# Moving most of the last step's (z − 1)·h products from the vector engine to GpSimd, and reordering the closing transposes

A Trainium2 kernel in raw Bass, reviewed for correctness before it was run.

## The reference

~~~python
import numpy as np
import jax
import jax.numpy as jnp
def _softmax(x, axis=-1):
    return jax.nn.softmax(x, axis=axis)
def _gelu(x):
    return jax.nn.gelu(x, approximate=True)
def _silu(x):
    return jax.nn.silu(x)
def _sigmoid(x):
    return jax.nn.sigmoid(x)
def _layernorm(x, axis=-1, eps=1e-5):
    m = jnp.mean(x, axis=axis, keepdims=True)
    v = jnp.var(x, axis=axis, keepdims=True)
    return (x - m) / jnp.sqrt(v + eps)
def _scatter_add(tgt, idx, src, axis=0):
    return tgt.at[idx].add(src)
def _segment_sum(src, seg, n):
    return jax.ops.segment_sum(src, seg, n)
kernel_name = 'mk_adj_preln_d2_adj_128_8f1b4a'
def setup_inputs(seed: int = 0):
    np.random.seed(seed)
    _w = jnp.asarray
    def _rec_inputs():
        import jax
        import jax.numpy as jnp
        _gk = jax.random.key(seed)
        x = 7.22e-05 + 1 * jax.random.normal(jax.random.fold_in(_gk, 1), (16, 1024, 128), jnp.float32)
        _a = jax.random.bernoulli(jax.random.fold_in(_gk, 2), 0.015625, (1024, 1024))
        _a = jnp.logical_or(_a, jnp.eye(1024, dtype=bool))
        _af = _a.astype(jnp.float32)
        _af = _af * jax.random.uniform(jax.random.fold_in(_gk, 3), (1024, 1024), jnp.float32, 0.05, 1)
        adj = _af
        return x, adj
    x, adj = _rec_inputs()
    def _L0_gnn_setup():
        import jax, jax.numpy as jnp
        import numpy as np
        B, N, C_IN, C_OUT = (8, 8192, 128, 128)
        key = jax.random.key(seed)
        k1, k2, k3, k4 = jax.random.split(key, 4)
        stdv = 1.0 / np.sqrt(C_OUT)
        X = jax.random.normal(k1, (B, N, C_IN), dtype=jnp.float32)
        adj = jax.random.uniform(k2, (N, N), dtype=jnp.float32)
        weight = jax.random.uniform(k3, (C_IN, C_OUT), minval=-stdv, maxval=stdv, dtype=jnp.float32)
        bias = jax.random.uniform(k4, (C_OUT,), minval=-stdv, maxval=stdv, dtype=jnp.float32)
        return {'X': X, 'adj': adj, 'weight': weight, 'bias': bias}
    _L0_gnn_all = _L0_gnn_setup()
    _L0_gnn_in = {k: v for k, v in _L0_gnn_all.items() if k in ('weight', 'bias', )}
    del _L0_gnn_all
    def _L1_gnn_setup():
        import jax, jax.numpy as jnp
        import numpy as np
        B, N, D = (32, 1024, 128)
        TIME_STEP = 5
        key = jax.random.key(seed)
        ks = jax.random.split(key, 12)
        s2 = 1.0 / np.sqrt(2 * D)
        s1 = 1.0 / np.sqrt(D)
        return {'input': jax.random.normal(ks[0], (B, N, D), jnp.float32), 'in_matrix': jax.random.uniform(ks[1], (N, N), jnp.float32), 'out_matrix': jax.random.uniform(ks[2], (N, N), jnp.float32), 'w3_w': jax.random.normal(ks[3], (D, 2 * D), jnp.float32) * s2, 'w3_b': jnp.zeros((D,), jnp.float32), 'u3_w': jax.random.normal(ks[4], (D, D), jnp.float32) * s1, 'u3_b': jnp.zeros((D,), jnp.float32), 'w4_w': jax.random.normal(ks[5], (D, 2 * D), jnp.float32) * s2, 'w4_b': jnp.zeros((D,), jnp.float32), 'w5_w': jax.random.normal(ks[6], (D, 2 * D), jnp.float32) * s2, 'w5_b': jnp.zeros((D,), jnp.float32), 'u5_w': jax.random.normal(ks[7], (D, D), jnp.float32) * s1, 'u5_b': jnp.zeros((D,), jnp.float32), 'time_step': TIME_STEP}
    _L1_gnn_all = _L1_gnn_setup()
    _L1_gnn_in = {k: v for k, v in _L1_gnn_all.items() if k in ('w3_w', 'w3_b', 'u3_w', 'u3_b', 'w4_w', 'w4_b', 'w5_w', 'w5_b', 'u5_w', 'u5_b', )}
    del _L1_gnn_all
    return {
        "x": x,
        "adj": adj,
        "L0_gnn_weight": _L0_gnn_in["weight"],
        "L0_gnn_bias": _L0_gnn_in["bias"],
        "L1_gnn_w3_w": _L1_gnn_in["w3_w"],
        "L1_gnn_w3_b": _L1_gnn_in["w3_b"],
        "L1_gnn_u3_w": _L1_gnn_in["u3_w"],
        "L1_gnn_u3_b": _L1_gnn_in["u3_b"],
        "L1_gnn_w4_w": _L1_gnn_in["w4_w"],
        "L1_gnn_w4_b": _L1_gnn_in["w4_b"],
        "L1_gnn_w5_w": _L1_gnn_in["w5_w"],
        "L1_gnn_w5_b": _L1_gnn_in["w5_b"],
        "L1_gnn_u5_w": _L1_gnn_in["u5_w"],
        "L1_gnn_u5_b": _L1_gnn_in["u5_b"],
    }
def reference(x, adj, L0_gnn_weight, L0_gnn_bias, L1_gnn_w3_w, L1_gnn_w3_b, L1_gnn_u3_w, L1_gnn_u3_b, L1_gnn_w4_w, L1_gnn_w4_b, L1_gnn_w5_w, L1_gnn_w5_b, L1_gnn_u5_w, L1_gnn_u5_b):
    import jax
    import jax.numpy as jnp
    def _L0_gnn_ref(X, adj, weight, bias):
        import jax, jax.numpy as jnp
        import numpy as np
        B, N, C_IN, C_OUT = (8, 8192, 128, 128)
        support = jnp.einsum('bnc,co->bno', X, weight)
        out = jnp.einsum('nm,bmo->bno', adj, support)
        return out + bias
    def _L1_gnn_ref(input, in_matrix, out_matrix, w3_w, w3_b, u3_w, u3_b, w4_w, w4_b, w5_w, w5_b, u5_w, u5_b, time_step):
        import jax, jax.numpy as jnp
        import numpy as np
        B, N, D = (32, 1024, 128)
        TIME_STEP = 5
        def step(h, _):
            m_in = jnp.einsum('nm,bmd->bnd', in_matrix, h)
            m_out = jnp.einsum('nm,bmd->bnd', out_matrix, h)
            av = jnp.concatenate([m_in, m_out], axis=-1)
            u3 = h @ u3_w.T + u3_b
            z = jax.nn.sigmoid(av @ w3_w.T + w3_b + u3)
            r = jax.nn.sigmoid(av @ w4_w.T + w4_b + u3)
            hv = jnp.tanh(av @ w5_w.T + w5_b + (r * h @ u5_w.T + u5_b))
            h = (1.0 - z) * h + z * hv
            return (h, None)
        h, _ = jax.lax.scan(step, input, None, length=time_step)
        return h
    h = jnp.maximum(_layernorm(x, axis=-1), 0.0)
    x = x + _L0_gnn_ref(h, adj, L0_gnn_weight, L0_gnn_bias)
    h = jnp.maximum(_layernorm(x, axis=-1), 0.0)
    x = x + _L1_gnn_ref(h, adj, adj, L1_gnn_w3_w, L1_gnn_w3_b, L1_gnn_u3_w, L1_gnn_u3_b, L1_gnn_w4_w, L1_gnn_w4_b, L1_gnn_w5_w, L1_gnn_w5_b, L1_gnn_u5_w, L1_gnn_u5_b, 5)
    return x
_drawn_inputs = setup_inputs
def setup_inputs(seed=0):
    import zlib
    import numpy as np
    out = dict(_drawn_inputs(seed))
    spreads = {'L1_gnn_w3_b': (0.0, 0.1),
     'L1_gnn_u3_b': (0.0, 0.1),
     'L1_gnn_w4_b': (0.0, 0.8),
     'L1_gnn_w5_b': (0.0, 0.1),
     'L1_gnn_u5_b': (0.0, 0.1)}
    factors = {}
    for name, (base, spread) in spreads.items():
        noise = np.random.default_rng([zlib.crc32(name.encode()), seed]).standard_normal(out[name].shape)
        drawn = base * np.exp(spread * noise) if base else spread * noise
        out[name] = jnp.asarray(drawn.astype(out[name].dtype))
    for name, factor in factors.items():
        out[name] = (out[name] * factor).astype(out[name].dtype)
    return out
~~~

## The kernel before

This version passed the check below.

Parts that the change does not touch are left out, as marked.

~~~python
import concourse.bass as bass
from concourse import mybir
from contextlib import ExitStack
def gnn_kernel(nc, x, adj, w0, b0, w3, b3, u3, c3, w4, b4, w5, b5, u5, c5, out):
    F32 = mybir.dt.float32
    F16 = mybir.dt.float16
    I32 = mybir.dt.int32
    ACT = mybir.ActivationFunctionType
    ALU = mybir.AluOpType
    BATCHES, NODES, D = x.shape
    P = 128
    BLOCKS = NODES // P
    HALF = NODES // 2
    HB = BLOCKS // 2
    GROUPS = BATCHES // 4
    STEPS = 5
    END = STEPS - 1
    ROUNDS = 2 + 2 * STEPS
    EPS = 1e-5
    K_A0, K_S1, K_S2, K_A1, K_S3, K_B1, K_S4 = range(7)
    KS = 7
    STEP_ORDER = (K_A0, K_S1, K_S2, K_A1, K_S3, K_B1, K_S4)
    LAYER_ORDER = (K_A0, K_S1, K_S2, K_S3, K_A1, K_B1, K_S4)
    FIRST_ORDER = (K_A0, K_A1, K_S1, K_S2, K_S3, K_B1, K_S4)
    K_Y12 = KS
    DIRECT = ((0, K_A0, K_A1), (2, K_A0, K_A1), (3, K_Y12, K_S4), (1, K_Y12, K_S4))
    DIRECT_RANK = {0: 0, 2: 1, 3: 2, 1: 3}
    PLACE = {K_A0: 0, K_A1: 1, K_B1: 3, K_S2: 4, K_S4: 5, K_S3: 6, K_S1: 7}
    QUARTERS = (0, 3, 2, 1)
    POS = {0: 0, 3: 1, 2: 2, 1: 3}
    SIDES = (slice(0, 4, 3), slice(1, 3))
    SCALE16 = 1024.0
    TOP_EXP = 12
    M_SCALE = 2.0 ** -21
    M_EXP = 10 - 21
    EXP_UNIT = float(1 << 23)
    LEAST_EXP = 37.0
    NEWTON_STEPS = 3
    MOMENT_OPS = 6 + 4 * NEWTON_STEPS
    OPENING_OPS = 5 + 3 * NEWTON_STEPS
    RSQRT_GUESS = float(0x5F3759DF)
# ... lines 42 to 45 left out
    with ctx:
        def sb(name, shape, dt=F32):
            return ctx.enter_context(nc.sbuf_tensor(name, shape, dt))
        def two(name, shape, dt=F32):
            return [sb(f"{name}_{s}", shape, dt) for s in range(2)]
        def bank(name):
            return ctx.enter_context(nc.psum_tensor(name, [P, HALF], F32))
        def sem(name):
            return ctx.enter_context(nc.semaphore(name))
# ... lines 55 to 74 left out
        GATES, CAND = range(2)
# ... lines 76 to 79 left out
        w_scale = sb("w_scale", [P, 2])
        w_inv = sb("w_inv", [P, 2])
        BZ, BR, BV = range(3)
        bias_in = sb("bias_in", [P, 5])
        bias = sb("bias", [P, 3])
        b0_rows = sb("b0_rows", [P, D])
        h16_hi = two("h16_hi", [P, 4, HALF], F16)
        h16_lo = two("h16_lo", [P, 4, HALF], F16)
        s16 = sb("s16", [P, 2, 4, HALF], F16)
        s16_hi, s16_lo = s16[:, 0, :, :], s16[:, 1, :, :]
        t2_rows = s16[:, :, :, :].rearrange("p s q n -> p (s q n)").bitcast(F32).rearrange(
            "p (b q k) -> p b q k", b=HB, k=HB)
        nx_hi = sb("nx_hi", [P, 8, HB, D], F16)
        nx_lo = sb("nx_lo", [P, 8, HB, D], F16)
        ny_hi = sb("ny_hi", [P, 8, HB, D], F16)
        ny_lo = sb("ny_lo", [P, 8, HB, D], F16)
        n16_hi = [s16_hi.rearrange("p q (b d) -> p q b d", b=HB), ny_hi]
        n16_lo = [s16_lo.rearrange("p q (b d) -> p q b d", b=HB), ny_lo]
        END_PLACE = ((0, 1, 2, 3), (0, 4, 2, 7))
        END_PARTS = ((slice(0, 2), slice(2, 4)), (slice(0, 8, 4), slice(2, 8, 5)))
        xr = [sb(f"xr{k}", [P, 2 * BLOCKS, D])[:, :, :] for k in range(3)]
        xr.append(area[:, 3, :, :].rearrange("p q n -> p (q n)").rearrange("p (b d) -> p b d", d=D))
        ysc = sb("ysc", [P, 2 * BLOCKS, D])
        m_hi = sb("m_hi", [P, 4, HALF], F16)
        m_lo = sb("m_lo", [P, 4, HALF], F16)
        rh = sb("rh", [P, 4, HALF])
        m_sum = rh
        cand = rh
        y12 = [rh[:, 2 * half:2 * half + 2, :].rearrange("p q n -> p (q n)").bitcast(F16).rearrange(
            "p (b n) -> p b n", b=HB) for half in range(2)]
        rh_hi = sb("rh_hi", [P, 4, HALF], F16)
        rh_lo = sb("rh_lo", [P, 4, HALF], F16)
        w_raw, w_in = (half[:, :, :].rearrange("p q n -> p (q n)").bitcast(F32)[:, 0:6 * D].rearrange(
            "p (k d) -> p k d", d=D) for half in (rh_hi, rh_lo))
        stats = two("stats", [P, 2 * BLOCKS, 6])
        mean = two("mean", [P, 2 * BLOCKS])
        gap = two("gap", [P, 2 * BLOCKS])
# ... lines 117 to 123 left out
        U_BANK = {0: ps_u[0], 3: ps_u[1], 2: ps_u[2], 1: ps_u[0]}
        V_BANK = {0: ps_v[0], 3: ps_v[1], 2: ps_v[0], 1: ps_v[1]}
        L_BANK = {0: ps_v[0], 3: ps_v[1], 2: ps_u[0], 1: ps_u[1]}
        END_BANK = {0: ps_u[0], 3: ps_u[1], 2: ps_u[2], 1: ps_a}
        ps_adj = ps_u + ps_v
        P_BANK = {K_A0: ps_a, K_S1: ps_c, K_S2: ps_a, K_A1: ps_b, K_S3: ps_a, K_B1: ps_a, K_S4: ps_c}
        OPENS = (K_A0, K_S1, K_A1)
# ... lines 131 to 153 left out
        x_loaded = [sem(f"x_loaded{k}") for k in range(4)]
        stored = [sem(f"stored{k}") for k in range(4)]
        turn_asked = sem("turn_asked")
        turned_hi = [sem(f"turned_hi{k}") for k in range(KS)]
        turned_lo = [sem(f"turned_lo{k}") for k in range(KS)]
        end_hi_in = [sem(f"end_hi_in{k}") for k in range(2)]
        end_lo_in = [sem(f"end_lo_in{k}") for k in range(2)]
        first_in = [[sem(f"first_in{s}{k}") for k in range(2)] for s in range(2)]
        prod_done = sem("prod_done")
        r_done = sem("r_done")
        z_done = sem("z_done")
        v_done = sem("v_done")
        l0_done = sem("l0_done")
        end_done = sem("end_done")
        minus_done = sem("minus_done")
        last_hi_in = [sem(f"last_hi_in{q}") for q in range(4)]
        last_lo_in = [sem(f"last_lo_in{q}") for q in range(4)]
        last_part_done = sem("last_part_done")
        kept_done = sem("kept_done")
        moved_done = sem("moved_done")
        last_h_done = sem("last_h_done")
        evac_done = sem("evac_done")
        m_hi_done = sem("m_hi_done")
        h16_hi_done = sem("h16_hi_done")
        s16_hi_done = sem("s16_hi_done")
        r_ready = sem("r_ready")
        z_ready = sem("z_ready")
        rh_hi_done = sem("rh_hi_done")
        cand_ready = sem("cand_ready")
        y_ready = [sem(f"y_ready{layer}") for layer in range(2)]
        n_hi_done = [sem(f"n_hi_done{layer}") for layer in range(2)]
        y_late_done = sem("y_late_done")
        y_late_op = sem("y_late_op")
        c_done = sem("c_done")
        m_lo_done = sem("m_lo_done")
        h16_lo_done = sem("h16_lo_done")
        s_done = sem("s_done")
        s16_lo_done = sem("s16_lo_done")
        rh_done = sem("rh_done")
        rh_lo_done = sem("rh_lo_done")
        diff_done = sem("diff_done")
# ... lines 195 to 214 left out
        T_ROWS = {K_A0: A11, K_A1: A12, K_Y12: A21, K_S4: A22, K_S1: A11, K_S2: t2_rows, K_S3: A21, K_B1: A12}
        T_ORDER = (K_A0, K_A1, K_Y12, K_S4, K_S1, K_S2, K_S3, K_B1)
        def t_block(half, k):
            return y12[half] if k == K_Y12 else (t_hi, t_lo)[half][:, k, :, :]
        T_RANK = {k: n for n, k in enumerate(T_ORDER)}
        T_SUMMED = {K_S1: 1, K_S2: 2, K_S3: 3, K_B1: 4}
        def all_rounds(layer, step):
            layer(0, 0)
            layer(0, 1)
            for p in range(GROUPS):
                for t in range(END):
                    step(p, t, 0)
                    step(p, t, 1)
                if p + 1 < GROUPS:
                    layer(p + 1, 0)
                step(p, END, 0)
                if p + 1 < GROUPS:
                    layer(p + 1, 1)
                step(p, END, 1)
        def final(p):
            return p == GROUPS - 1
        def layer_before(p, t, slot):
            if slot == 0 and t == 0 and p == 0:
                return 0, 1
            if t == END and not final(p):
                return p + 1, slot
            return None
        def n_step(p, t, slot):
            return 2 * STEPS * p + 2 * t + slot
        def n_sum(p, t, slot):
# ... lines 245 to 267 left out
        def moments(e, p, layer, slot):
# ... lines 269 to 275 left out
            e.tensor_tensor(mean[slot][:, :], st[:, :, 1], st[:, :, 4], op=ALU.add)
            e.tensor_tensor(g[:, :], st[:, :, 1], st[:, :, 4], op=ALU.subtract)
            e.tensor_tensor(v[:, :], st[:, :, 2], st[:, :, 5], op=ALU.add).then_inc(op, 1)
            e.wait_ge(op, c + 1)
            e.tensor_tensor(g[:, :], g[:, :], g[:, :], op=ALU.mult)
            e.tensor_scalar(mean[slot][:, :], mean[slot][:, :], -0.5, None, ALU.mult)
            e.tensor_scalar(v[:, :], v[:, :], 1.0 / D, EPS, ALU.mult, ALU.add).then_inc(op, 1)
            wait_apart(2)
            e.tensor_scalar(g[:, :], g[:, :], 0.25, None, ALU.mult).then_inc(op, 1)
            e.wait_ge(op, c + 3)
            e.tensor_tensor(v[:, :], v[:, :], g[:, :], op=ALU.add).then_inc(op, 1)
            wait_apart(4)
            e.tensor_scalar(r[:, :].bitcast(I32), v[:, :].bitcast(I32), -0.5, RSQRT_GUESS, ALU.mult, ALU.add)
            e.tensor_scalar(g[:, :], v[:, :], 0.5, None, ALU.mult).then_inc(op, 1)
            for k in range(NEWTON_STEPS):
                last_by = SCALE16 if k == NEWTON_STEPS - 1 else 1.0
# ... lines 292 to 350 left out
        def _(sp):
# ... lines 352 to 407 left out
            def turn_first(p, slot):
# ... lines 409 to 413 left out
                for q in range(4):
                    for done, source, dest in ((n_hi_done[1], ny_hi if in_ny(p, slot) else nx_hi, h16_hi[slot]),
                                               (n_lo_done[1], ny_lo if in_ny(p, slot) else nx_lo, h16_lo[slot])):
                        sp.wait_ge(done, 4 * n + 1 + q // 2)
# ... lines 418 to 452 left out
            all_rounds(layer, step)
            n = n_layer(GROUPS - 1, 0)
            for k, batch in enumerate((1, 0)):
                sp.wait_ge(out_ready, 2 * n + 1 + k)
                sp.dma_start(out_dram[:, BATCHES - 4 + batch, :], xr[n % 4][:, BLOCKS * batch:BLOCKS * (batch + 1), :
                                                                            ].rearrange("p b d -> p (b d)")
                             ).then_inc(stored[n % 4], 16)
            n = n_layer(GROUPS - 1, 1)
            for q in QUARTERS:
                sp.wait_ge(out_ready, 2 * n + 1 + POS[q])
                sp.dma_start(out_dram[:, BATCHES - 2 + q // 2, (q % 2) * HB * D:(q % 2 + 1) * HB * D],
                             flat(quarter(xr[n % 4], q))).then_inc(stored[n % 4], 16)
            for k in range(4):
                sp.wait_ge(stored[k], 16 * (GROUPS // 2 + {n % 4: 3, (n - 1) % 4: 1}.get(k, 0)))
        @block.gpsimd
        def _(pool):
            pool.memset(ones[:, :], 1.0)
            pool.memset(ident[:, :], 0.0).then_inc(ident_done, 1)
            pool.wait_ge(ident_done, 1)
            pool.affine_select(out=ident[:, :], in_=ident[:, :], compare_op=ALU.not_equal, fill=1.0, base=0,
                               pattern=[[-1, P]], channel_multiplier=1).then_inc(ident_done, 1)
            def scale_weights():
                pool.wait_ge(top_ready, 1)
                pool.wait_ge(w_maxed, 1)
                nc.gpsimd.tensor_scalar(w_max[:, 3:5], w_max[:, 3:5], 1.0 / SCALE16, None, ALU.mult)
                nc.gpsimd.tensor_scalar(w_max[:, 0:3], w_max[:, 0:3], m_inv[:, :], 1.0, ALU.mult, ALU.mult
                                        ).then_inc(w_op, 1)
                pool.wait_ge(w_op, 1)
                nc.gpsimd.tensor_scalar(w_max[:, 1:2], w_max[:, 1:2], w_max[:, 0:1], None, ALU.max)
                nc.gpsimd.tensor_scalar(w_max[:, 2:3], w_max[:, 2:3], w_max[:, 4:5], None, ALU.max
                                        ).then_inc(w_op, 1)
                pool.wait_ge(w_op, 2)
                nc.gpsimd.tensor_scalar(w_max[:, 1:2], w_max[:, 1:2], w_max[:, 3:4], None, ALU.max).then_inc(w_op, 1)
                pool.wait_ge(w_op, 3)
                nc.gpsimd.tensor_scalar(w_exp[:, :], w_max[:, 1:3].bitcast(I32), 1.0 / EXP_UNIT, LEAST_EXP,
                                        ALU.mult, ALU.max).then_inc(w_op, 1)
                pool.wait_ge(w_op, 4)
                nc.gpsimd.tensor_scalar(w_scale[:, :].bitcast(I32), w_exp[:, :], -EXP_UNIT,
                                        (254 + TOP_EXP) * EXP_UNIT, ALU.mult, ALU.add)
                nc.gpsimd.tensor_scalar(w_inv[:, :].bitcast(I32), w_exp[:, :], EXP_UNIT, -TOP_EXP * EXP_UNIT,
                                        ALU.mult, ALU.add).then_inc(w_op, 1)
                pool.wait_ge(w_op, 5)
                for w, by, also in ((WZR, GATES, m_inv[:, :]), (WR, GATES, m_inv[:, :]), (WV, CAND, m_inv[:, :]),
                                    (UZR, GATES, 1.0 / SCALE16), (UV, CAND, 1.0 / SCALE16)):
                    last = nc.gpsimd.tensor_scalar(w_raw[:, w, :], w_raw[:, w, :], w_scale[:, by:by + 1], also,
                                                   ALU.mult, ALU.mult)
                last.then_inc(w_scaled, 1)
            def bias_x(p, slot):
                n = n_layer(p, slot)
                pool.wait_ge(b0_in, 16)
                pool.wait_ge(y_ready[0], 4 * n + 4)
                pool.dma_start(xr[n % 4], b0_rows[:, :].unsqueeze(1).to_broadcast([P, 2 * BLOCKS, D]),
                               accum_op=ALU.add).then_inc(x_biased[slot], 16)
            def normalise_late(slot):
                n = n_layer(0, slot)
                pool.wait_ge(moment_op[1], MOMENT_OPS * (n + 1))
                pool.wait_ge(n_lo_done[slot], 8 - 4 * slot)
                for b in range(2 * HB, 4 * HB):
                    last = nc.gpsimd.tensor_scalar(ysc[:, b, :], xr[n][:, b, :], rstd[slot][:, b:b + 1],
                                                   shift[slot][:, b:b + 1], ALU.mult, ALU.add)
                last.then_inc(y_late_op, 1)
                pool.wait_ge(y_late_op, slot + 1)
                nc.gpsimd.tensor_scalar(ysc[:, 2 * HB:4 * HB, :], ysc[:, 2 * HB:4 * HB, :], 0.0, None, ALU.max
                                        ).then_inc(y_late_done, 1)
            moments(pool, 0, 0, 0)
            bias_x(0, 0)
            moments(pool, 0, 0, 1)
            scale_weights()
            bias_x(0, 1)
            for slot in range(2):
                normalise_late(slot)
            pool.wait_ge(top_spread, 1)
            nc.gpsimd.tensor_scalar(minus_ident, ident[:, :], -1.0, None, ALU.mult).then_inc(minus_done, 1)
            for p in range(1, GROUPS):
                for slot in range(2):
                    moments(pool, p, 0, slot)
                for slot in range(2):
                    bias_x(p, slot)
                for slot in range(2):
                    moments(pool, p, 1, slot)
        @block.tensor
        def _(pe):
            pe.wait_ge(ident_done, 2)
            def transpose_rows(k, js=range(HB)):
                for j in js:
                    unit = HB * T_RANK[k] + j
                    if k in T_SUMMED:
                        pe.wait_ge(t_sum_done, T_SUMMED[k])
                    else:
                        pe.wait_ge(adj_in_done[j + (HB if k in (K_Y12, K_S4) else 0)], 16)
                    if unit >= len(ps_adj):
                        pe.wait_ge(t_hi_done, unit - len(ps_adj) + 1)
                        pe.wait_ge(t_lo_done, unit - len(ps_adj) + 1)
                    for i in range(HB):
                        last = nc.tensor.transpose(ps_adj[unit % len(ps_adj)][:, i * P:(i + 1) * P],
                                                   T_ROWS[k][:, j, :, i], ident[:, :])
                    last.then_inc(adjT_done, 1)
            def transpose_weights():
                pe.wait_ge(w_scaled, 1)
# ... lines 552 to 557 left out
            def block_product(k, a_hi, a_lo, js=range(HB)):
                opens, o = k in OPENS, P_BANK[k]
                for j in js:
                    for n, (a, b) in enumerate(((a_hi, t_hi), (a_hi, t_lo), (a_lo, t_hi))):
                        last = nc.tensor.matmul(o[:, :], a[:, PLACE[k], j, :], b[:, k, j, :],
                                                start=(opens and j == 0 and n == 0), stop=(j == HB - 1 and n == 2),
# ... lines 564 to 581 left out
            def direct_product(g, q):
# ... lines 583 to 587 left out
                batch = q // 2
                for half, k in enumerate(DIRECT[DIRECT_RANK[q]][1:]):
                    pe.wait_ge(t_hi_done, HB * (T_RANK[k] + 1))
                    pe.wait_ge(t_lo_done, HB * (T_RANK[k] + 1))
                    pe.wait_ge(n_hi_done[0], 4 * g + 2 * batch + 2)
                    pe.wait_ge(n_lo_done[0], 4 * g + 2 * batch + 2)
                    for j in range(HB):
                        for n, (a, b) in enumerate(((ny_hi, 0), (ny_hi, 1), (ny_lo, 0))):
                            last = nc.tensor.matmul(o[:, :], a[:, 4 * g + q - q % 2 + half, j, :],
                                                    t_block(b, k)[:, j, :], start=(half == 0 and j == 0 and n == 0),
# ... lines 598 to 601 left out
            def layer_product(p, slot, k, js=range(HB)):
                n = n_layer(p, slot)
                if js[0] == 0:
                    bank_free(g_layer(p, slot), k)
                    pe.wait_ge(n_hi_done[0], split_count(n, k))
                    pe.wait_ge(n_lo_done[0], split_count(n, k))
                block_product(k, ny_hi, ny_lo, js)
            def rest_of_layer(p, slot):
                layer_product(p, slot, K_S1)
# ... lines 611 to 616 left out
            def step_product(p, t, slot, k):
# ... lines 618 to 629 left out
                if t == 0 and in_ny(p, slot):
                    block_product(k, ny_hi, ny_lo)
                else:
                    block_product(k, nx_hi, nx_lo)
# ... lines 634 to 667 left out
            def layer(p, slot):
# ... lines 669 to 685 left out
                elif p == 0:
# ... lines 687 to 690 left out
                    pe.wait_ge(t_lo_done, HB * (T_RANK[K_S2] + 1))
                    for q in QUARTERS:
                        layer_out(0, 0, q)
                    direct_product(1, 2)
# ... lines 695 to 700 left out
                    pe.wait_ge(t_lo_done, (KS + 1) * HB)
                    for q in QUARTERS[:3]:
                        layer_out(0, 1, q)
                else:
                    s = n_step(p - 1, END, 0) if slot == 1 else n_step(p - 1, END - 1, 1)
                    layer_product(p, slot, K_A0)
                    v_product(s, 2)
                    v_product(s, 1)
                    rest_of_layer(p, slot)
            def step(p, t, slot):
                g, s, before = g_step(p, t, slot), n_step(p, t, slot), layer_before(p, t, slot)
                step_product(p, t, slot, K_A0)
                if before is None:
                    v_product(s - 1, 2)
                    v_product(s - 1, 1)
                else:
                    if s > 0:
                        pe.wait_ge(cand_ready, 4 * s)
                        pe.wait_ge(z_ready, 4 * s)
                    for q in QUARTERS[3:] if p == 0 and t == 0 else QUARTERS:
                        layer_out(*before, q)
                if order_of(p, t, slot) == FIRST_ORDER:
# ... lines 723 to 733 left out
                else:
                    pe.wait_ge(h16_lo_done, 2 * (s - 1))
                if before is not None:
                    pe.wait_ge(x1_ready, 4 * n_layer(*before) + 4)
                if s > 0:
                    pe.wait_ge(z_ready, 4 * s)
                u_product(slot, 0)
                u_product(slot, 3)
# ... lines 742 to 745 left out
                u_product(slot, 2)
                z_product(s, 0)
                r_product(g, 2)
                z_product(s, 3)
                pe.wait_ge(z_ready, 4 * s + 1)
                u_product(slot, 1)
                r_product(g, 1)
                v_product(s, 0)
                z_product(s, 2)
                v_product(s, 3)
                z_product(s, 1)
            all_rounds(layer, step)
            s = n_step(GROUPS - 1, END, 1)
            v_product(s, 2)
            v_product(s, 1)
            pe.wait_ge(z_ready, 4 * s + 4)
            pe.wait_ge(minus_done, 1)
            def turn_kept(q):
                pe.wait_ge(kept_done, POS[q] + 1)
                for k in range(HB):
                    c = slice(k * P, (k + 1) * P)
                    nc.tensor.matmul(END_BANK[q][:, c], h[1][:, q, c], minus_ident, start=(k == 0), stop=True,
                                     skip_group_check=(k > 0))
            def turn_moved(q):
                pe.wait_ge(moved_done, POS[q] + 1)
                for k in range(HB):
                    c = slice(k * P, (k + 1) * P)
                    last = nc.tensor.matmul(END_BANK[q][:, c], cand[:, q, c], ident[:, :], start=False,
                                            stop=True, skip_group_check=True)
                last.then_inc(end_done, 1)
            def turn_state(q):
                pe.wait_ge(last_h_done, POS[q] + 1)
                for k in range(HB):
                    c = slice(k * P, (k + 1) * P)
                    last = nc.tensor.transpose(END_BANK[q][:, c], cand[:, q, c], ident[:, :])
                last.then_inc(end_done, 1)
            turn_state(0)
            turn_kept(2)
            turn_state(3)
            turn_kept(1)
            turn_moved(2)
            turn_moved(1)
        @block.scalar
        def _(act):
            act.dma_start(w_raw[:, L0, :], w0).then_inc(w0_in, 16)
            nc.scalar.preload_act_table(ACT.Sigmoid)
            act.wait_ge(adj_in_done[HB - 1], 16)
            for n, w in enumerate((w3, w4, w5)):
                act.dma_start(w_in[:, 2 * n:2 * n + 2, :], w.rearrange("o (a c) -> o a c", a=2)
                              ).then_inc(weights_in, 16)
            for k, w in ((UZR, u3), (UV, u5)):
                act.dma_start(w_raw[:, k, :], w).then_inc(weights_in, 16)
            for n, v in enumerate((b3, c3, b4, b5, c5)):
                act.dma_start(bias_in[:, n:n + 1], v.rearrange("(d a) -> d a", a=1)).then_inc(biases_in, 16)
            act.dma_start(b0_rows[:, :], b0.partition_broadcast(P)).then_inc(b0_in, 16)
            def round_rows(k, js=range(HB)):
                for j in js:
                    unit = HB * T_RANK[k] + j
                    act.wait_ge(adjT_done, unit + 1)
# ... lines 805 to 835 left out
            def round_n(p, layer, slot, part):
                n, dest = n_layer(p, slot), nx_hi if layer == 1 and not in_ny(p, slot) else ny_hi
                rows4 = ysc[:, :, :].rearrange("p (q b) d -> p q (b d)", q=4)
                dest8 = dest[:, :, :, :].rearrange("p k b d -> p k (b d)")
# ... lines 840 to 895 left out
            def sigmoid_z(s, q):
# ... lines 897 to 900 left out
                nc.scalar.activation(z[:, q, :], U_BANK[q][:, :], ACT.Sigmoid, bias=bias[:, BZ:BZ + 1],
                                     scale=w_inv[:, GATES:GATES + 1]).then_inc(z_ready, 1)
            def round_rh(s, q):
                act.wait_ge(rh_done, 4 * s + POS[q] + 1)
                nc.scalar.activation(rh_hi[:, q, :], rh[:, q, :], ACT.Copy).then_inc(rh_hi_done, 1)
            def layer(p, slot):
# ... lines 907 to 1066 left out
        def _(dve):
# ... lines 1068 to 1154 left out
            def layer_sum(p, slot):
# ... lines 1156 to 1164 left out
                for k, q in enumerate(QUARTERS):
# ... lines 1166 to 1169 left out
                    if k > 0:
                        quarter_stats(QUARTERS[k - 1])
                quarter_stats(QUARTERS[3])
            def rest_n(p, layer, slot, part):
                n, hi, lo = n_layer(p, slot), *((nx_hi, nx_lo) if layer == 1 and not in_ny(p, slot) else (ny_hi, ny_lo))
                rows4 = ysc[:, :, :].rearrange("p (q b) d -> p q (b d)", q=4)
                hi8 = hi[:, :, :, :].rearrange("p k b d -> p k (b d)")
# ... lines 1177 to 1199 left out
            def first_h(p, slot, parts=range(2)):
                for k in parts:
                    part = (slice(None), slice(2 * k, 2 * k + 2), slice(None))
                    dve.wait_ge(first_in[slot][k], 4 * 16 * (p + 1))
                    nc.vector.tensor_add(h[slot][part], h16_hi[slot][part], h16_lo[slot][part]
# ... lines 1205 to 1210 left out
            def rest_m(g, q):
# ... lines 1212 to 1215 left out
                nc.vector.scalar_tensor_tensor(out=m_lo[:, q, :], in0=source, scalar=M_SCALE, in1=m_hi[:, q, :],
                                               op0=ALU.mult, op1=ALU.subtract).then_inc(m_lo_done, 1)
            def new_state(s, slot, side):
                part = (slice(None), SIDES[side], slice(None))
                dve.wait_ge(cand_ready, 4 * s + 2 * side + 2)
                nc.vector.scalar_tensor_tensor(out=cand[part], in0=cand[part], scalar=SCALE16, in1=h[slot][part],
                                               op0=ALU.mult, op1=ALU.subtract).then_inc(diff_done, 1)
                dve.wait_ge(z_ready, 4 * s + 2 * side + 2)
                dve.wait_ge(diff_done, 2 * s + side + 1)
                nc.vector.tensor_mul(cand[part], cand[part], z[part]).then_inc(zdiff_done, 1)
                dve.wait_ge(zdiff_done, 2 * s + side + 1)
                nc.vector.tensor_add(h[slot][part], h[slot][part], cand[part]).then_inc(h_ready, 1)
            def rest_h16(s, slot, side):
                part = (slice(None), SIDES[side], slice(None))
                dve.wait_ge(h16_hi_done, 2 * s + side + 1)
                nc.vector.tensor_sub(h16_lo[slot][part], h[slot][part], h16_hi[slot][part]).then_inc(h16_lo_done, 1)
# ... lines 1232 to 1245 left out
            def rest_s(e, part):
                two_of = (slice(None), slice(2 * part, 2 * part + 2), slice(None))
                dve.wait_ge(s16_hi_done, 2 * e + part + 1)
                for k in ((K_S1, K_S2), (K_S3, K_S4))[part]:
# ... lines 1250 to 1252 left out
            def times_h(s, slot, q):
                dve.wait_ge(r_ready, 4 * s + POS[q] + 1)
                nc.vector.tensor_mul(rh[:, q, :], rh[:, q, :], h[slot][:, q, :]).then_inc(rh_done, 1)
            def rest_rh(s, q):
                dve.wait_ge(rh_hi_done, 4 * s + POS[q] + 1)
# ... lines 1258 to 1265 left out
                nc.vector.scalar_tensor_tensor(out=x1, in0=part, scalar=1.0 / SCALE16, in1=x1, op0=ALU.mult,
                                               op1=ALU.add).then_inc(out_ready if high else out_lo_ready, 1)
            def last_output(q, high, second):
                n = n_layer(GROUPS - 1, 0)
                x1 = quarter(xr[n % 4], q)
                dve.wait_ge((last_hi_in if high else last_lo_in)[q], 16)
                if second:
                    dve.wait_ge(last_part_done, POS[q] + 1)
                op = nc.vector.scalar_tensor_tensor(
                    out=x1, in0=(n16_hi if high else n16_lo)[0][:, END_PLACE[0][q], :, :], scalar=1.0 / SCALE16,
                    in1=x1, op0=ALU.mult, op1=ALU.add)
                if not second:
                    op.then_inc(last_part_done, 1)
                elif q in (1, 2):
                    op.then_inc(out_ready, 1)
            def keep(s, q):
                dve.wait_ge(z_ready, 4 * s + POS[q] + 1)
                nc.vector.scalar_tensor_tensor(out=h[1][:, q, :], in0=z[:, q, :], scalar=1.0, in1=h[1][:, q, :],
                                               op0=ALU.subtract, op1=ALU.mult).then_inc(kept_done, 1)
            def move(s, q):
                dve.wait_ge(cand_ready, 4 * s + POS[q] + 1)
                nc.vector.scalar_tensor_tensor(out=cand[:, q, :], in0=cand[:, q, :], scalar=SCALE16, in1=z[:, q, :],
                                               op0=ALU.mult, op1=ALU.mult).then_inc(moved_done, 1)
            def last_h(q):
                dve.wait_ge(kept_done, POS[q] + 1)
                dve.wait_ge(moved_done, POS[q] + 1)
                nc.vector.tensor_sub(cand[:, q, :], cand[:, q, :], h[1][:, q, :]).then_inc(last_h_done, 1)
            def layer(p, slot):
                g = g_layer(p, slot)
                if p == 0 and slot == 0:
                    statistics0(0, 0)
                    for b in range(BLOCKS):
                        block_top(b)
                    top_factors()
                    rest_rows(K_A0)
                    rest_n(0, 0, 0, 0)
                    rest_rows(K_A1)
# ... lines 1303 to 1335 left out
                else:
                    t, other = (END, 0) if slot == 1 else (END - 1, 1)
                    s, e = n_step(p - 1, t, other), n_sum(p - 1, t, other)
                    if slot == 1:
                        rest_n(p, 0, 1, 2)
# ... lines 1341 to 1362 left out
            def step(p, t, slot):
                g, s, before = g_step(p, t, slot), n_step(p, t, slot), layer_before(p, t, slot)
                other, first0, first1 = 1 - slot, t == 0 and slot == 0, t == 0 and slot == 1
                if before is None:
                    before_t = t if slot == 1 else (t - 1) % STEPS
                    before_p = p if s % (2 * STEPS) > 0 else p - 1
# ... lines 1369 to 1449 left out
                    rest_n(0, 1, 1, 1)
                rest_rh(s, 0)
                sum_m(g, 1, order_of(p, t, slot))
                rest_rh(s, 3)
                rest_m(g, 1)
                if first0:
                    sum_n(p, 1, 1, [0])
                if last:
                    last_output(1, True, False)
                if steps_ahead(p, t, slot, END, 0):
                    sum_n(p + 1, 0, 1, [1])
                if steps_ahead(p, t, slot, 3, 0):
                    rest_n(p + 1, 0, 0, 0)
                if steps_ahead(p, t, slot, 3, 1):
                    sum_n(p + 1, 0, 0, [1])
                times_h(s, slot, 2)
                if last:
                    last_output(1, False, True)
                    keep(s, 0)
                if first0:
                    sum_n(p, 1, 1, [1])
                if steps_ahead(p, t, slot, END, 1):
                    rest_n(p + 1, 1, 0, 2)
                times_h(s, slot, 1)
                rest_rh(s, 2)
                if last:
                    keep(s, 3)
                rest_rh(s, 1)
                if last:
                    keep(s, 2)
                if first0:
                    rest_n(p, 1, 1, 2)
                    first_h(p, 1, range(1))
                if steps_ahead(p, t, slot, END, 1):
                    rest_n(p + 1, 1, 0, 3)
                if steps_ahead(p, t, slot, 1, 1):
                    statistics0(p + 1, 0)
                if steps_ahead(p, t, slot, 2, 1):
                    statistics0(p + 1, 1)
                if steps_ahead(p, t, slot, 3, 0):
                    rest_n(p + 1, 0, 0, 1)
                    sum_n(p + 1, 0, 0, [0])
                if steps_ahead(p, t, slot, 3, 1):
                    rest_n(p + 1, 0, 0, 2)
                    rest_n(p + 1, 0, 0, 3)
                if p > 0 and t in (1, 2) and slot == 0:
                    for batch in range(2):
                        output(p - 1, 1, t == 2, batch)
            dve.sem_inc(c_done, 6)
            dve.sem_inc(n_sum_done[0], 8)
            all_rounds(layer, step)
            s, n = n_step(GROUPS - 1, END, 1), n_layer(GROUPS - 1, 1)
            move(s, 0)
            last_h(0)
            keep(s, 1)
            move(s, 3)
            last_h(3)
            move(s, 2)
            move(s, 1)
            for q in QUARTERS:
                dve.wait_ge(end_done, POS[q] + 1)
                x1 = flat(quarter(xr[n % 4], q))
                nc.vector.scalar_tensor_tensor(out=x1, in0=END_BANK[q][:, :], scalar=1.0 / SCALE16, in1=x1,
                                               op0=ALU.mult, op1=ALU.add).then_inc(out_ready, 1)
_INS = ["x", "adj", "L0_gnn_weight", "L0_gnn_bias", "L1_gnn_w3_w", "L1_gnn_w3_b", "L1_gnn_u3_w", "L1_gnn_u3_b",
        "L1_gnn_w4_w", "L1_gnn_w4_b", "L1_gnn_w5_w", "L1_gnn_w5_b", "L1_gnn_u5_w", "L1_gnn_u5_b"]
def kernel(**inputs):
    import numpy as _np
    import concourse.bacc as _bacc
    from concourse import mybir as _mybir
    from concourse.bass_utils import run_bass_kernel_spmd as _run
    nc = _bacc.Bacc("TRN2", target_bir_lowering=False, num_devices=1)
    arrays, args = {}, []
    for name in _INS:
        a = _np.ascontiguousarray(inputs[name])
        arrays[f"in_{name}_dram"] = a
        args.append(nc.dram_tensor(f"in_{name}_dram", a.shape, _mybir.dt.from_np(a.dtype), kind="ExternalInput").ap())
    shape = inputs["x"].shape
    args.append(nc.dram_tensor("out_0_dram", shape, _mybir.dt.float32, kind="ExternalOutput").ap())
# ... lines 1529 to 1532 left out
~~~

## The change

At the final step of slot 1, GpSimd now forms (z − 1)·h for three of the four quarters. It uses two instructions per quarter and a scratch view `z_less` laid over `ny_hi`, which is no longer needed. This takes three instructions off the busy vector engine. Quarter 2 now has its new state built on the vector engine and transposed once, like quarters 0 and 3. Only quarter 1 keeps the two-part accumulation on the tensor engine, signalled by its own semaphore `kept_last`.

~~~diff
--- before.py
+++ after.py
@@ -94,8 +94,9 @@
         ny_hi = sb("ny_hi", [P, 8, HB, D], F16)
         ny_lo = sb("ny_lo", [P, 8, HB, D], F16)
         n16_hi = [s16_hi.rearrange("p q (b d) -> p q b d", b=HB), ny_hi]
         n16_lo = [s16_lo.rearrange("p q (b d) -> p q b d", b=HB), ny_lo]
+        z_less = ny_hi[:, :, :, :].rearrange("p k b d -> p (k b d)").bitcast(F32).rearrange("p (q n) -> p q n", q=4)
         END_PLACE = ((0, 1, 2, 3), (0, 4, 2, 7))
         END_PARTS = ((slice(0, 2), slice(2, 4)), (slice(0, 8, 4), slice(2, 8, 5)))
         xr = [sb(f"xr{k}", [P, 2 * BLOCKS, D])[:, :, :] for k in range(3)]
         xr.append(area[:, 3, :, :].rearrange("p q n -> p (q n)").rearrange("p (b d) -> p b d", d=D))
@@ -168,9 +169,11 @@
         minus_done = sem("minus_done")
         last_hi_in = [sem(f"last_hi_in{q}") for q in range(4)]
         last_lo_in = [sem(f"last_lo_in{q}") for q in range(4)]
         last_part_done = sem("last_part_done")
+        less_done = sem("less_done")
         kept_done = sem("kept_done")
+        kept_last = sem("kept_last")
         moved_done = sem("moved_done")
         last_h_done = sem("last_h_done")
         evac_done = sem("evac_done")
         m_hi_done = sem("m_hi_done")
@@ -529,8 +532,16 @@
                 for slot in range(2):
                     bias_x(p, slot)
                 for slot in range(2):
                     moments(pool, p, 1, slot)
+            s = n_step(GROUPS - 1, END, 1)
+            for k, q in enumerate(QUARTERS[:3]):
+                pool.wait_ge(z_ready, 4 * s + POS[q] + 1)
+                nc.gpsimd.tensor_scalar(z_less[:, q, :], z[:, q, :], 1.0, None, ALU.subtract).then_inc(less_done, 1)
+                pool.wait_ge(less_done, k + 1)
+                pool.wait_ge(rh_done, 4 * s + POS[q] + 1)
+                nc.gpsimd.tensor_tensor(h[1][:, q, :], h[1][:, q, :], z_less[:, q, :], op=ALU.mult
+                                        ).then_inc(kept_done, 1)
         @block.tensor
         def _(pe):
             pe.wait_ge(ident_done, 2)
             def transpose_rows(k, js=range(HB)):
@@ -760,9 +771,9 @@
             v_product(s, 1)
             pe.wait_ge(z_ready, 4 * s + 4)
             pe.wait_ge(minus_done, 1)
             def turn_kept(q):
-                pe.wait_ge(kept_done, POS[q] + 1)
+                pe.wait_ge(kept_last, 1)
                 for k in range(HB):
                     c = slice(k * P, (k + 1) * P)
                     nc.tensor.matmul(END_BANK[q][:, c], h[1][:, q, c], minus_ident, start=(k == 0), stop=True,
                                      skip_group_check=(k > 0))
@@ -779,12 +790,11 @@
                     c = slice(k * P, (k + 1) * P)
                     last = nc.tensor.transpose(END_BANK[q][:, c], cand[:, q, c], ident[:, :])
                 last.then_inc(end_done, 1)
             turn_state(0)
-            turn_kept(2)
+            turn_kept(1)
             turn_state(3)
-            turn_kept(1)
-            turn_moved(2)
+            turn_state(2)
             turn_moved(1)
         @block.scalar
         def _(act):
             act.dma_start(w_raw[:, L0, :], w0).then_inc(w0_in, 16)
@@ -1280,9 +1290,9 @@
                     op.then_inc(out_ready, 1)
             def keep(s, q):
                 dve.wait_ge(z_ready, 4 * s + POS[q] + 1)
                 nc.vector.scalar_tensor_tensor(out=h[1][:, q, :], in0=z[:, q, :], scalar=1.0, in1=h[1][:, q, :],
-                                               op0=ALU.subtract, op1=ALU.mult).then_inc(kept_done, 1)
+                                               op0=ALU.subtract, op1=ALU.mult).then_inc(kept_last, 1)
             def move(s, q):
                 dve.wait_ge(cand_ready, 4 * s + POS[q] + 1)
                 nc.vector.scalar_tensor_tensor(out=cand[:, q, :], in0=cand[:, q, :], scalar=SCALE16, in1=z[:, q, :],
                                                op0=ALU.mult, op1=ALU.mult).then_inc(moved_done, 1)
@@ -1464,20 +1474,15 @@
                     sum_n(p + 1, 0, 0, [1])
                 times_h(s, slot, 2)
                 if last:
                     last_output(1, False, True)
-                    keep(s, 0)
                 if first0:
                     sum_n(p, 1, 1, [1])
                 if steps_ahead(p, t, slot, END, 1):
                     rest_n(p + 1, 1, 0, 2)
                 times_h(s, slot, 1)
                 rest_rh(s, 2)
-                if last:
-                    keep(s, 3)
                 rest_rh(s, 1)
-                if last:
-                    keep(s, 2)
                 if first0:
                     rest_n(p, 1, 1, 2)
                     first_h(p, 1, range(1))
                 if steps_ahead(p, t, slot, END, 1):
@@ -1502,10 +1507,11 @@
             move(s, 0)
             last_h(0)
             keep(s, 1)
             move(s, 3)
+            move(s, 2)
             last_h(3)
-            move(s, 2)
+            last_h(2)
             move(s, 1)
             for q in QUARTERS:
                 dve.wait_ge(end_done, POS[q] + 1)
                 x1 = flat(quarter(xr[n % 4], q))
~~~

## The check

The check is the build for the chip, then a run in the instruction-level simulator with its race detector on. The run must end, and the outputs must be finite and agree with the reference within bounds. The ways it can end:

A. it passes
B. a data race: two accesses to the same memory (SBUF, PSUM or DRAM) that nothing orders, a PSUM bank conflict among them
C. a semaphore race: a wait that different increments can meet, or an increment or clear that is not ordered with a wait and can change what the wait sees
D. deadlock or hang: instructions wait on each other for ever, whether the build finds the cycle, the simulator stops, or the run times out
E. NaN or inf turns up in an output or on the way
F. wrong values: finite, but they differ from the reference by more than the check allows
G. a read of memory that was never written or still holds another tile's data, or an access out of bounds
H. the build refuses the kernel: no space, an operand or instruction that the hardware rules do not allow, or a check of the builder such as low-precision accumulation
I. the chip stops the program with an error

## The review, before the run

**`z_less` over `ny_hi` (highest risk).** The shape fits: 8·4·128 fp16 values are 2048 fp32 values, or 4 × 512. The overwrite must follow every use of `ny_hi`.
- The last vector read shown is `output(p - 1, 1, t == 2, batch)` at p = 3, t = 2, slot 0, which reads the high half turned into `n16_hi[1] = ny_hi`.
- Slot 0 of the last group lands in `n16_hi[0]`, which is `s16`. Slot 1 ends through `END_BANK`. No layer follows the last group.
- `block_product(k, ny_hi, ny_lo)` in a step needs t = 0, and the `turn_first` DMAs are awaited through `first_in`.
- GpSimd writes only after `pool.wait_ge(z_ready, 4 * s + POS[q] + 1)` with s = 39. The path from that vector read runs through later `h_ready` increments, the fp16 split, the turns, the products and the sigmoid. The overwrite is therefore ordered, not merely later.

**`h[1]` updated in place by GpSimd.** The last vector read of each quarter before the update is `times_h`. `pool.wait_ge(rh_done, 4 * s + POS[q] + 1)` covers it, because quarters advance in the order 0, 3, 2, 1. ScalarE's split of `h[1]` feeds `u_product`, so it precedes z. `keep(s, 1)` touches quarter 1 only, so the engines write disjoint ranges. `last_h` reads after `kept_done`.

**Same-engine hazard on GpSimd.** `z_less` is written, then `pool.wait_ge(less_done, k + 1)` stands before the multiply that reads it. The counts are 1, 2, 3.

**Lost `z_ready` waits on the vector engine.** `move` reads z but waits only for `cand_ready`; the removed `keep` calls used to wait for z first.
- `move` of quarters 3, 2 and 1 follows `keep(s, 1)`, which waits for 4s+4.
- `move(s, 0)` comes before that call. The tensor engine runs `pe.wait_ge(z_ready, 4 * s + 1)` before `v_product(s, 0)`, whose result feeds the activation that raises `cand_ready` to 4s+1. Quarter 0 of z is therefore complete.
- `rest_rh` and `times_h` run in every other step without a `keep`, so they did not depend on the removed waits.

**Counts.**
- `kept_done`: GpSimd increments for 0, 3, 2; `last_h` waits for 1, 2, 3.
- `moved_done`: order 0, 3, 2, 1; waits are 1, 2, 3, and 4 in `turn_moved(1)`.
- `last_h_done`: order 0, 3, 2; `turn_state` waits for 1, 2, 3.
- `kept_last`: one increment, one wait for 1.
- `end_done`: states 0, 3, 2, then moved 1, matching the closing loop's `POS[q] + 1`.
- Each changed semaphore has one producing engine.

**Deadlock.** The vector engine finishes `move` and `last_h` without waiting on the closing transposes. GpSimd needs only z and `rh_done`. `v_product(s, 2)` and `v_product(s, 1)` are issued before the tensor engine's closing waits, so `move(s, 2)` ahead of `last_h(3)` makes no cycle.

**PSUM.** The four `END_BANK` entries are distinct. All z evacuations are covered by `pe.wait_ge(z_ready, 4 * s + 4)`. Between `turn_kept(1)` and `turn_moved(1)` the tensor engine writes only `ps_u[1]` and `ps_u[2]`, so the open sum in `ps_a` keeps its written-bits. The Trainium skill's PSUM page says GpSimd cannot reach PSUM; its new operands are all SBUF.

**Numerics and legality.** `cand - h[1]` is z·hv·1024 − (z − 1)·h, the same update as before. Quarter 2 gets its sum in fp32 before one transpose. The fp32 GpSimd forms match those already used in `moments`, with subtract as the operation. Every scratch byte is written before it is read.

**Least trust:** the lifetime of `ny_hi`, because parts of its DMA and vector code are not shown. The visible uses all close.

Chances: A 90%, B 5%, C 1%, D 1%, E 0.5%, F 1%, G 0.5%, H 1%, I 0%.
Forecast: A.

## The result

The version passed the check. It also gave the right result on a Trainium2 chip.

## Which parts matter

Each of these was run through the same check:

- the change without its part at lines 764 to 764 (from `pe.wait_ge(kept_done, POS[q] + 1)`) of the kernel before: deadlocked ("DeadlockException: Deadlock detected! / simulate(): machine quiescent with 43 timeline(s) still parked — deadlock: /   core 0 I-11532: parked on DeviceAcquire { device: Engine { engine: PE, component: WAIT_STAGE }, role: OTHER, parts: DeviceParts { mask: 65535, mode: 0 } }")
- the change without its part at lines 783 to 1284 (from `turn_kept(2)`) of the kernel before: failed with a semaphore race ("SemaphoreRace: DVE (I-18432) waits for semaphore $176 kept_done >= 2, which can be met by Pool (I-2271) (incremented it to 2) and also by Pool (I-2271) (incremented it to 2), Pool (I-2276) (incremented it to 4): on hardware the wait may pass after either.")

## Why

**One counter for each producer.** The first risk is that the (z − 1)·h products now come from two engines. GpSimd raises `kept_done` for quarters 0, 3 and 2. The vector engine raises `kept_last` once, in `keep(s, 1)`. The waits in `last_h` need `kept_done` at 1, 2 and 3, and each value has one meaning because one in-order queue makes it.

The second run with a part left out shows what the split buys. It puts `keep` back on `kept_done` and also restores the old order of the turns. The check then reports a semaphore race on `kept_done >= 2`, a wait of the vector engine. That is the count `last_h(3)` uses.

Only three GpSimd increments exist, yet the message shows GpSimd taking the counter to 4, so the restored vector increment is in the count. On the vector engine `keep(s, 1)` stands before `last_h(3)`. Quarter 0 from GpSimd plus quarter 1 from `keep` could therefore make 2 while quarter 3 is unfinished. In that version nothing raises `kept_last` either, but the run stopped at the race.

**The tensor engine's wait had to follow.** `turn_kept(1)` now has `pe.wait_ge(kept_last, 1)`. With the old line it waits for `kept_done` at POS[1] + 1 = 4, and the counter ends at 3. The first run with a part left out deadlocks. In code order `turn_state(0)` comes first, then `turn_kept(1)`, which has no increment left to meet it. Behind it stand `turn_state(3)`, `turn_state(2)` and `turn_moved(1)`, so `end_done` stays at 1 and the vector engine's closing loop cannot pass its second wait, for 2. The message names the tensor engine's wait stage, which agrees, though it does not name the line.

**`h[1]` changed in place.** GpSimd waits for `z_ready` and then `pool.wait_ge(rh_done, 4 * s + POS[q] + 1)`. With s = 39 the counts for quarters 0, 3 and 2 are 157, 158 and 159. The second wait holds the write until `times_h` has read the quarter. The lines shown give no other such order for every quarter (not run; ScalarE's order is not shown).

**Scratch over `ny_hi`.** `z_less` covers the whole buffer as fp32, 2048 values per partition. The visible uses end before z of step 39 exists: `output(p - 1, 1, t == 2, batch)`, whose body is only partly shown, appears to be the last to read it, at p = 3, t = 2, slot 0. The last group's slot 0 output goes through `n16_hi[0]`, which lies in `s16`, and slot 1 through `END_BANK`. The full version passed with the race detector on. No run left this part out, and some users of the buffer are not visible.

**z read by `move(s, 0)`.** The removed `keep(s, 0)` used to wait for z. Now the order is indirect: the tensor engine passes `pe.wait_ge(z_ready, 4 * s + 1)` before `v_product(s, 0)`, whose result feeds the candidate that `cand_ready` announces.

**PSUM.** Quarter 1 keeps an open sum in `ps_a` from `turn_kept(1)` to `turn_moved(1)`. The transposes between them write `ps_u[1]` and `ps_u[2]`. The Trainium skill's PSUM page says a clearing write acts on its own bank, so the open sum survives.

**Order of results.** `end_done` rises for quarters 0, 3, 2, 1, the order the closing loop reads. `moved_done` rises in the same order, so `last_h(2)` finds 3 and `turn_moved(1)` finds 4.

**Not settled.** The evidence does not show whether the `less_done` wait is needed, nor whether the change saves time.

## On a chip

The version also gave the right result on a Trainium2 chip, so what stays open is speed: no timing is shown. By the Trainium skill's SBUF page, a vector instruction with two SBUF inputs and a GpSimd instruction that reads SBUF exclude each other on a shared port, so the moved products may hold up the closing vector work.

## The review in hindsight

The forecast of A was right. The deciding step was the count table: "`kept_done`: GpSimd increments for 0, 3, 2; `last_h` waits for 1, 2, 3", "`kept_last`: one increment, one wait for 1", and "Each changed semaphore has one producing engine". The two runs with a part left out fail on exactly these points, one by a wait for a count that is never reached and one by two engines raising one counter.

The review also closed the less obvious matter of the lost `z_ready` waits by following `move(s, 0)` back through the tensor engine. It rightly gave least trust to the lifetime of `ny_hi` and said that some of its users were not visible. The pass supports that argument, but no run with a part left out tests it. No real flaw stands out.

## What to carry to other kernels

When part of a loop's work moves to another engine and nothing orders the two engines' increments, give each producing engine its own semaphore: a shared counter can reach the awaited value by the wrong engine's increment. Then recompute every wait on the old counter, since a wait for a total that the remaining increments cannot reach never ends. When a removed instruction carried a wait, find what now orders the reads and writes that came after it.
